# A change to a kernel

A Trainium2 kernel in raw Bass. Each change is traced through the code before it is run; then its result is given, and at the end why.

## The inputs

From the reference program:

~~~python
kernel_name = 'mk_flamingo_gated_d1_seqx_r4_2958f5'
~~~

The reference program's inputs, by name, type and shape:

~~~text
x: float32 [16, 256, 256]
ctx_1024: float32 [16, 256, 256]
g_xattn: float32 [1]
g_ffn: float32 [1]
L0_xattn_igate_w: float32 [8, 768]
L0_xattn_igate_b: float32 [8]
L0_xattn_fgate_w: float32 [8, 768]
L0_xattn_fgate_b: float32 [8]
L0_xattn_ln_scale: float32 [256]
L0_ffn_gate_w: float32 [256, 8]
L0_ffn_ew1: float32 [8, 256, 512]
L0_ffn_ew2: float32 [8, 256, 512]
L0_ffn_ew3: float32 [8, 512, 256]
L0_ffn_sw1: float32 [256, 512]
L0_ffn_sw2: float32 [256, 512]
L0_ffn_sw3: float32 [512, 256]
~~~

## The kernel

This version passes the check below. Parts that the changes do not touch are left out, as marked.

~~~python
from contextlib import ExitStack
import concourse.bass as bass
from concourse import mybir
F32 = mybir.dt.float32
F16 = mybir.dt.float16
BF16 = mybir.dt.bfloat16
I32 = mybir.dt.int32
U32 = mybir.dt.uint32
ALU = mybir.AluOpType
ACT = mybir.ActivationFunctionType
AX = mybir.AxisListType
P = 128
LN_EPS = 1e-5
DEN_EPS = 1e-6
MASKED = -1e30
def at(n, count=1):
    return bass.ds(n, count)
def wait_from(eng, sem, value):
    if isinstance(value, int) and value <= 0:
        return
    eng.wait_ge(sem, value)
class Steps:
    def __init__(self, eng, sem, base=0):
        self.eng, self.sem, self.base, self.n = eng, sem, base, 0
    def then(self, instruction):
        instruction.then_inc(self.sem, 1)
        self.n += 1
        self.eng.wait_ge(self.sem, self.base + self.n)
def stepped(eng, unroll, total, step):
    for u in range(unroll):
        step(u, u, 0)
    with eng.Fori(1, total // unroll) as i:
        for u in range(unroll):
            step(unroll * i + u, u, i)
def looped(eng, unroll, first, end, step):
    with eng.Fori(0, (end - first) // unroll) as i:
        for u in range(unroll):
            step(unroll * i + (first + u), (first + u) % unroll, i + (first + u) // unroll)
def flamingo_block(nc, x, ctx_in, g_xattn, g_ffn, igate_w, igate_b, fgate_w, fgate_b, ln_scale,
                   gate_w, ew1, ew2, ew3, sw1, sw2, sw3, out):
# ... lines 41 to 46 stand in the diff
    TT = B * TPB
    C = D // P
    HPC = NH // C
    BH = B * NH
    assert BH == P and DH == 32 and HID == 4 * P and TPB == 2
    QK_SCALE = DH ** -0.5
    KH = HID // P
    PIECE = C * HID
    PIECES = 3 * (E + 1)
    TOP = 2
    NT = (TOP * TT * P + E * (P - 1)) // P
    ROW = 2 * D + 32
    es = ExitStack()
    with es:
        def sb(name, shape, dt, stack=es):
            return stack.enter_context(nc.sbuf_tensor(name, shape, dt))
        def sem(name):
            return es.enter_context(nc.semaphore(name))
# ... lines 65 to 67 left out
        qk = nc.dram_tensor("qk_split", [B, 2, 2, NH, DH, S], F16, kind="Internal").ap()
        slots = nc.dram_tensor("slots", [NT * P, ROW // 2], U32, kind="Internal").ap()
        am = nc.dram_tensor("gate_parts", [3, 2, BH, S], BF16, kind="Internal").ap()
        ident = sb("ident", [P, P], F32)
        ident_h = sb("ident_h", [P, P], F16)
# ... lines 73 to 75 left out
        xs = sb("xs", [P, TT, D], F32)
        half = sb("half", [P, TT], F32)
        small = sb("small", [P, 8, TT], F32)
        mean = sb("mean", [P, TT], F32)
        rstd = sb("rstd", [P, TT], F32)
        stats = sb("stats", [P, TT, 6], F32)
        gains = sb("gains", [P, 2], F32)
        gains_in = sb("gains_in", [P, 2], F32)
        ps = es.enter_context(nc.psum_tensor("ps", [P, 8, 512], F32))
        early = ExitStack()
        with early:
# ... lines 87 to 93 stand in the diff
            gw_tmp = sb("gw_tmp", [P, C, 2 * NH], F32, early)
            c_raw = sb("c_raw", [P, 4, TPB, D], F32, early)
            qn = sb("qn", [P, 2, TPB, D], F32, early)
            split = sb("split", [P, 2, 2, 2, C, S], F16, early)
            g_tok = sb("g_tok", [P, TPB, 2, BH], F32, early)
            bias = sb("bias", [P, 2], F32, early)
            ones = sb("ones", [P, S], F32, early)
            zf = sb("zf", [P, S], F32, early)
            zt = sb("zt", [P, S], F32, early)
            lf = sb("lf", [P, S], F32, early)
            cs = sb("cs", [P, S], F32, early)
            am32 = sb("am32", [P, 2, S], F32, early)
            am_r = sb("am_r", [P, 2, S], F32, early)
            am_p = sb("am_p", [P, 3, 2, S], BF16, early)
            nd = sb("nd", [P, S], F32, early)
            en_h = sb("en_h", [P, S], F32, early)
            en = sb("en", [P, TPB, BH], F32, early)
            ks = sb("ks", [3 * DH, 2, NH, S], F16, early)
            qs = sb("qs", [3 * DH, 2, NH, S], F16, early)
            a_rows = sb("a_rows", [6, 2, NH, S], BF16, early)
# ... lines 114 to 120 stand in the diff
        xr = xr_w[:].bitcast(F16)
        stage = sb("stage", [P, 2, PIECE], F32)
        xt = sb("xt", [P, 2, 2 * D], F16)
        slot_i = sb("slot_i", [P, TOP, TT], U32)
        tile_e = sb("tile_e", [P, NT], I32)
        routing = ExitStack()
        with routing:
            xn = sb("xn", [P, 2, D], F32, routing)
            rg = sb("rg", [P, C, E], F32, routing)
            rg16 = sb("rg16", [P, 2, C, E], F16, routing)
# ... lines 131 to 148 left out
        rows = rows_w[:].bitcast(F16)
        act_g = sb("act_g", [P, 2, HID], F32)
        hid = sb("hid", [P, 2, HID], F32)
        hid_t = sb("hid_t", [P, 2, 2, HID], F16)
        y = sb("y", [P, 2, D], F32)
        meta = xr_w[:, :, D:ROW // 2].bitcast(F32)
        gates_ps = ps[:, 4, :].rearrange("p (t g n) -> p t g n", t=TPB, g=2)
        x_in = [sem(f"x_in{u}") for u in range(4)]
        c_in = [sem(f"c_in{u}") for u in range(4)]
        gw_in, vec_in = sem("gw_in"), sem("vec_in")
        consts, pool_step, half_set = sem("consts"), sem("pool_step"), sem("half_set")
        gw_tr, gw_ready = sem("gw_tr"), sem("gw_ready")
        var_ready, rstd_ready = sem("var_ready"), sem("rstd_ready")
        qn_ready, q_tr, k_tr, hi_ready, lo_ready = (sem(n) for n in ("qn_ready", "q_tr", "k_tr", "hi_ready", "lo_ready"))
        split_out = [sem(f"split_out{u}") for u in range(2)]
        gates_done, v_ready = sem("gates_done"), sem("v_ready")
        g_copied, g_tr, exp_ready, ln_ready, nabs_ready = (sem(n) for n in ("g_copied", "g_tr", "exp_ready", "ln_ready", "nabs_ready"))
        nd_ready, en_ready, en_tr, en_tok = (sem(n) for n in ("nd_ready", "en_ready", "en_tr", "en_tok"))
# ... lines 167 to 175 stand in the diff
        xn_ready, xhi_ready, xlo_ready, row_tr, row_copied, logits_done = (
            sem(n) for n in ("xn_ready", "xhi_ready", "xlo_ready", "row_tr", "row_copied", "logits_done"))
        lg_read, gap_ready, gap_exp, hot_ready, ranks_done = (
            sem(n) for n in ("lg_read", "gap_ready", "gap_exp", "hot_ready", "ranks_done"))
        dve_e, routed, meta_set, scattered = sem("dve_e"), sem("routed"), sem("meta_set"), sem("scattered")
        stage_in = [sem(f"stage_in{u}") for u in range(2)]
        rows_in = [sem(f"rows_in{u}") for u in range(4)]
        piece_hi, piece_lo = sem("piece_hi"), sem("piece_lo")
        x_tr, xt_ready, up1, up2, silu, hid_ready, hid_tr, hid_hi, hid_lo, down_done = (
            sem(n) for n in ("x_tr", "xt_ready", "up1", "up2", "silu", "hid_ready", "hid_tr", "hid_hi", "hid_lo",
                             "down_done"))
        y_ready, y_out = sem("y_ready"), [sem(f"y_out{u}") for u in range(2)]
        ye_ready, add_turn, added = sem("ye_ready"), sem("add_turn"), sem("added")
        block = es.enter_context(nc.Block())
        @block.sync
        def _(sp):
            def load_x(b, u, i):
                wait_from(sp, x_in[u], 16 * i)
                sp.dma_start(xs[:, at(TPB * b, TPB)], x_v[:, at(TPB * b, TPB)]).then_inc(x_in[u], 16)
            def load_ctx(b, u, i):
                wait_from(sp, k_tr, b - 3)
                wait_from(sp, v_ready, b - 3)
                sp.dma_start(c_raw[:, u], c_v[:, at(TPB * b, TPB)]).then_inc(c_in[u], 16)
            stepped(sp, 4, B, load_x)
            stepped(sp, 4, B, load_ctx)
            sp.wait_ge(am_out, 16)
# ... lines 202 to 208 stand in the diff
                                     qk[at(b), which, part].rearrange("o h d s -> d (o h) s")).then_inc(heads_in[u], 16)
                sp.dma_start(m_rows[0:3, u], am[:, 0, at(NH * b, NH), :]).then_inc(heads_in[u], 16)
                sp.dma_start(a_rows[3:6, u], am[:, 1, at(NH * b, NH), :]).then_inc(heads_in[u], 16)
            stepped(sp, 2, B, load_heads)
            def load_piece(src, slot):
                sp.dma_start(stage[:, slot], src).then_inc(stage_in[slot], 16)
            def expert_piece(e, m):
# ... lines 216 to 222 stand in the diff
            for k in (3, 4):
                sp.wait_ge(piece_lo, k - 1)
                load_piece(expert_piece(0, k - 3), k % 2)
            def store_shared(n, p):
                sp.wait_ge(y_ready, n + 1)
                sp.dma_start(out_v[:, at(n)], y[:, p:p + 1]).then_inc(y_out[p], 16)
            def shared_turn(n, u, e, m):
                store_shared(n - 1, (u - 1) % 2)
                sp.wait_ge(piece_lo, n + 3)
                load_piece(expert_piece(e, m), u % 2)
            with sp.Fori(0, 3) as i:
# ... lines 234 to 239 left out
            sp.wait_ge(scattered, 16 * TOP * TT)
            def load_rows(k, u, i):
                wait_from(sp, added, 16 * (k - 3))
                sp.dma_start(rows_w[:, u], slots[at(P * k, P), :]).then_inc(rows_in[u], 16)
# ... lines 244 to 247 left out
            looped(sp, 4, 4, NT - 3, load_rows)
            for k in range(NT - 3, NT):
                load_rows(k, k % 4, k // 4)
            sp.wait_ge(added, 16 * NT)
        @block.gpsimd
        def _(pool):
            order = Steps(pool, pool_step)
            pool.dma_start(gw_rows[0:NH, :], igate_w).then_inc(gw_in, 16)
            pool.dma_start(gw_rows[NH:2 * NH, :], fgate_w).then_inc(gw_in, 16)
            pool.dma_start(gains_in[:, 0:1], g_xattn.unsqueeze(0).partition_broadcast(P)).then_inc(vec_in, 16)
            pool.dma_start(gains_in[:, 1:2], g_ffn.unsqueeze(0).partition_broadcast(P)).then_inc(vec_in, 16)
            pool.dma_start(ln_gain[:], ln_scale.unsqueeze(0).partition_broadcast(P)).then_inc(vec_in, 16)
            for b in range(B):
                pool.dma_start(bias[NH * b:NH * (b + 1), 0:1], igate_b.unsqueeze(1)).then_inc(vec_in, 16)
                pool.dma_start(bias[NH * b:NH * (b + 1), 1:2], fgate_b.unsqueeze(1)).then_inc(vec_in, 16)
# ... lines 263 to 270 left out
            nc.gpsimd.tensor_copy(ident_b[:], ident[:]).then_inc(consts, 1)
            order.then(nc.gpsimd.memset(earlier[:], 1.0))
            order.then(nc.gpsimd.affine_select(out=earlier[:], in_=earlier[:], compare_op=ALU.is_ge, fill=0.0,
                                               base=-1, pattern=[[1, P]], channel_multiplier=-1))
            nc.gpsimd.memset(ones_b[:], 1.0)
            order.then(nc.gpsimd.memset(pad_row[:], 0))
            nc.gpsimd.iota(pad_row[:, D + E:D + E + 1].bitcast(I32), pattern=[[0, 1]], base=TT * P,
                           channel_multiplier=1).then_inc(pad_set, 1)
            pool.wait_ge(pad_set, 1)
            pool.dma_start(slots.rearrange("(t p) r -> p t r", p=P),
                           pad_row[:].unsqueeze(1).broadcast_to([P, NT, ROW // 2])).then_inc(pad_out, 16)
            pool.dma_start(out[TT * P:TT * P + P, :], pad_row[:, 0:D].bitcast(F32)).then_inc(pad_out, 16)
            nc.gpsimd.memset(half[:], -0.5).then_inc(half_set, 1)
# ... lines 284 to 304 stand in the diff
                order.then(nc.gpsimd.iota(count_i[:, 0:columns], pattern=pattern, base=base, channel_multiplier=0))
                order.then(nc.gpsimd.tensor_copy(dst, count_i[:, 0:columns]))
            number(rev[:], E, [[-1, E]], E)
            number(thresh[:], TT, [[P, TT]], 0)
            number(count_f[:], NT, [[1, NT]], 0)
            nc.gpsimd.memset(ones_t[:], 1.0).then_inc(numbers, 1)
            reciprocal_root(3)
            order.then(nc.gpsimd.memset(meta, 0.0))
            nc.gpsimd.iota(xr_w[:, :, D + E:D + E + 1].bitcast(I32), pattern=[[P, TT], [0, 1]], base=0,
                           channel_multiplier=1).then_inc(meta_set, 1)
# ... lines 315 to 324 left out
            def add_rows(k, u, i):
# ... lines 326 to 328 left out
                nc.gpsimd.indirect_dma_start(
                    out=out, out_offset=bass.IndirectOffsetOnAxis(
                        ap=rows_w[:, u, D + E:D + E + 1], axis=0),
                    in_=y[:, u % 2], in_offset=None, compute_op=ALU.add).then_inc(added, 16)
# ... lines 333 to 337 left out
        @block.scalar
        def _(act):
            act.wait_ge(vec_in, 16 * (3 + 2 * B))
            nc.scalar.activation(gains[:], gains_in[:], ACT.Tanh).then_inc(tanh_ready, 1)
# ... lines 342 to 345 left out
            def high(b, u, i):
# ... lines 347 to 350 left out
                nc.scalar.activation(split[:, p, 0, 0], ps[:, p], ACT.Copy).then_inc(hi_ready, 1)
                act.wait_ge(k_tr, b + 1)
                nc.scalar.activation(split[:, p, 1, 0], ps[:, 2 + p], ACT.Copy).then_inc(hi_ready, 1)
                if not isinstance(b, int) or b > 0:
                    store_split(b - 1, 1 - p)
            stepped(act, 4, B, high)
            store_split(B - 1, (B - 1) % 2)
            act.wait_ge(nabs_ready, 1)
            nc.scalar.activation(zt[:], zt[:], ACT.Exp).then_inc(exp_ready, 1)
            act.wait_ge(exp_ready, 1)
# ... lines 361 to 374 stand in the diff
                                     ACT.Copy).then_inc(piece_hi, 1)
            for k in range(3):
                piece_high(k, k % 2, k // 2)
            def copy_rows(n, p):
                act.wait_ge(row_tr, n + 1)
                wait_from(act, logits_done, n - 1)
                nc.scalar.activation(xt[:, p], ps[:, p, 0:D].bitcast(F16), ACT.Copy).then_inc(row_copied, 1)
            def row_high(n, p, i):
                act.wait_ge(xn_ready, n + 1)
                nc.scalar.activation(xr[:, at(n), 0:D].rearrange("p o d -> p (o d)"), xn[:, p], ACT.Copy).then_inc(xhi_ready, 1)
                if not isinstance(n, int) or n > 0:
                    copy_rows(n - 1, 1 - p)
            stepped(act, 2, TT, row_high)
            copy_rows(TT - 1, (TT - 1) % 2)
            act.wait_ge(gap_ready, 1)
            nc.scalar.activation(top[:, 4], top[:, 3], ACT.Exp).then_inc(gap_exp, 1)
            def copy_x(n, p):
                act.wait_ge(x_tr, n + 1)
                wait_from(act, up2, n - 1)
                nc.scalar.activation(xt[:, p], ps[:, 7, 0:D].bitcast(F16), ACT.Copy).then_inc(xt_ready, 1)
            def gate_silu(n, p):
                act.wait_ge(up1, n + 1)
                wait_from(act, hid_ready, n - 1)
                nc.scalar.activation(act_g[:, p], ps[:, p], ACT.Silu).then_inc(silu, 1)
            def hid_high(n, p):
                act.wait_ge(hid_tr, n + 1)
                wait_from(act, down_done, n - 1)
                nc.scalar.activation(hid_t[:, p, 0], ps[:, 4], ACT.Copy).then_inc(hid_hi, 1)
            def expert_y(k, u, i):
# ... lines 404 to 406 left out
                if isinstance(k, int) and k < 2:
                    act.wait_ge(y_out[k], 16 * (TT // 2))
                wait_from(act, added, 16 * (k - 1))
                nc.scalar.activation(y[:, u % 2], ps[:, 5, 0:D], ACT.Copy,
                                     scale=rows_w[:, u, D:D + E].bitcast(F32)[:, at(e)]).then_inc(ye_ready, 1)
# ... lines 412 to 438 left out
        def _(dve):
# ... lines 440 to 446 left out
            nc.vector.tensor_tensor(gw[:, :, 1], gw_sum[:], gw[:, :, 0], ALU.subtract).then_inc(gw_ready, 1)
            def layer_stats(n):
# ... lines 449 to 452 left out
                nc.vector.tensor_scalar(mean[:], small[:, 0], 0.5, None, ALU.mult)
                order.then(nc.vector.scalar_tensor_tensor(small[:, 3], small[:, 1], 0.25, small[:, 1], ALU.mult, ALU.mult))
                order.then(nc.vector.scalar_tensor_tensor(small[:, 4], small[:, 2], 1.0 / D, small[:, 3], ALU.mult, ALU.add))
                nc.vector.tensor_scalar(small[:, 6], small[:, 4], LN_EPS, None, ALU.add).then_inc(var_ready, 1)
                dve.wait_ge(rstd_ready, n)
            def x_stats(b, u, i):
                dve.wait_ge(x_in[u], 16 * i + 16)
                for t in range(TPB):
                    nc.vector.bn_stats(stats[:, at(TPB * b + t)], xs[:, at(TPB * b + t)])
            stepped(dve, 4, B, x_stats)
            order.then(nc.vector.memset(small[:, 7], 0.0))
            layer_stats(1)
            def queries(b, u, i):
                p = u % 2
                wait_from(dve, q_tr, b - 1)
                for t in range(TPB):
                    n = TPB * b + t
                    last = nc.vector.tensor_scalar(qn[:, p, t], xs[:, at(n)].rearrange("p o d -> p (o d)"),
                                                   mean[:, at(n)], rstd[:, at(n)], ALU.subtract, ALU.mult)
                last.then_inc(qn_ready, 1)
            def low(b, u, i):
                p = u % 2
                for w in range(2):
                    dve.wait_ge(hi_ready, 2 * b + w + 1)
                    nc.vector.tensor_tensor(split[:, p, w, 1].rearrange("p c s -> p (c s)"), ps[:, 2 * w + p],
                                            split[:, p, w, 0].rearrange("p c s -> p (c s)"),
                                            ALU.subtract).then_inc(lo_ready, 1)
# ... lines 480 to 482 left out
            stepped(dve, 4, B, queries_and_low)
            dve.wait_ge(gates_done, B)
            nc.vector.tensor_copy(g_tok[:].rearrange("p t g n -> p (t g n)"), ps[:, 4]).then_inc(g_copied, 1)
            dve.wait_ge(g_tr, 1)
            dve.wait_ge(vec_in, 16 * (3 + 2 * B))
            ig, fg = ps[:, 5, 0:S], ps[:, 5, S:2 * S]
            order.then(nc.vector.tensor_scalar(zf[:], fg, bias[:, 1:2], None, ALU.add))
            order.then(nc.vector.scalar_tensor_tensor(zt[:], zf[:], -1.0, zf[:], ALU.mult, ALU.min))
            nc.vector.tensor_scalar(zf[:], zf[:], 0.0, None, ALU.min).then_inc(nabs_ready, 1)
            dve.wait_ge(ln_ready, 1)
            order.then(nc.vector.tensor_tensor(lf[:], zf[:], zt[:], ALU.subtract))
            order.then(nc.vector.tensor_tensor_scan(cs[:], ones[:], lf[:], 0.0, ALU.mult, ALU.add))
            order.then(nc.vector.scalar_tensor_tensor(am32[:, 1], ig, bias[:, 0:1], cs[:], ALU.add, ALU.subtract))
            order.then(nc.vector.tensor_tensor_scan(lf[:], am32[:, 1], am32[:, 1], -3e38, ALU.max, ALU.max))
            nc.vector.tensor_tensor(nd[:], cs[:], lf[:], ALU.add).then_inc(nd_ready, 1)
            order.then(nc.vector.tensor_scalar(am32[:, 0], lf[:], -1.0, None, ALU.mult))
            order.then(nc.vector.tensor_copy(am_p[:, 0], am32[:]))
            order.then(nc.vector.tensor_tensor(am_r[:], am32[:], am_p[:, 0], ALU.subtract))
            order.then(nc.vector.tensor_copy(am_p[:, 1], am_r[:]))
# ... lines 502 to 547 stand in the diff
            nc.vector.tensor_tensor(rg16[:, 1], rg[:], rg16[:, 0], ALU.subtract).then_inc(rg_ready, 1)
            def piece_low(k, slot):
                dve.wait_ge(piece_hi, k + 1)
                nc.vector.tensor_tensor(w16[:, at(k), 1].rearrange("p o n -> p (o n)"), stage[:, slot],
                                        w16[:, at(k), 0].rearrange("p o n -> p (o n)"), ALU.subtract).then_inc(piece_lo, 1)
            for k in range(3):
                piece_low(k, k % 2)
            def row_low(n, p):
                dve.wait_ge(xhi_ready, n + 1)
                nc.vector.tensor_tensor(xr[:, at(n), D:2 * D].rearrange("p o d -> p (o d)"), xn[:, p],
                                        xr[:, at(n), 0:D].rearrange("p o d -> p (o d)"), ALU.subtract).then_inc(xlo_ready, 1)
            def normalise(n, p, i):
                wait_from(dve, xlo_ready, n - 1)
                nc.vector.tensor_scalar(xn[:, p], xs[:, at(n)].rearrange("p o d -> p (o d)"), mean[:, at(n)],
                                        rstd[:, at(n)], ALU.subtract, ALU.mult).then_inc(xn_ready, 1)
                if not isinstance(n, int) or n > 0:
                    row_low(n - 1, 1 - p)
            stepped(dve, 2, TT, normalise)
# ... lines 566 to 568 left out
            by_tile = lambda a: a.unsqueeze(2).broadcast_to([P, TT, E])
            by_expert = lambda a: a.unsqueeze(1).broadcast_to([P, TT, E])
            nc.vector.tensor_copy(lg[:].rearrange("p t e -> p (t e)"), ps[:, 6, 0:TT * E]).then_inc(lg_read, 1)
            dve.wait_ge(lg_read, 1)
            def pick(k, values, best):
                order.then(nc.vector.tensor_reduce(top[:, best], values[:], AX.X, ALU.max))
                order.then(nc.vector.tensor_tensor(tmp[:], values[:], by_tile(top[:, best]), ALU.is_equal))
                order.then(nc.vector.tensor_tensor(tmp[:], tmp[:], by_expert(rev[:]), ALU.mult))
# ... lines 577 to 579 left out
            order.then(nc.vector.scalar_tensor_tensor(lg[:], hot[:, 0], -3e38, lg[:], ALU.mult, ALU.add))
            pick(1, lg, 1)
            nc.vector.tensor_tensor(hot_b[:], hot[:, 0], hot[:, 1], ALU.add).then_inc(hot_ready, 1)
            nc.vector.tensor_tensor(top[:, 3], top[:, 1], top[:, 0], ALU.subtract).then_inc(gap_ready, 1)
            dve.wait_ge(gap_exp, 1)
            order.then(nc.vector.tensor_scalar(top[:, 5], top[:, 4], 1.0, None, ALU.add))
            order.then(nc.vector.reciprocal(top[:, 6], top[:, 5]))
            order.then(nc.vector.tensor_scalar(top[:, 6], top[:, 6], gains[:, 1:2], None, ALU.mult))
            order.then(nc.vector.tensor_tensor(top[:, 7], top[:, 4], top[:, 6], ALU.mult))
            order.then(nc.vector.tensor_tensor(tmp[:], hot[:, 0], by_tile(top[:, 6]), ALU.mult))
            order.then(nc.vector.tensor_tensor(pos[:], hot[:, 1], by_tile(top[:, 7]), ALU.mult))
            dve.wait_ge(meta_set, 1)
            nc.vector.tensor_tensor(meta[:, :, 0:E], tmp[:], pos[:], ALU.add).then_inc(meta_set, 1)
            dve.wait_ge(ranks_done, 1)
            before = ps[:, 6, 0:TT * E].rearrange("p (t e) -> p t e", e=E)
            totals = ps[:, 6, TT * E:2 * TT * E].rearrange("p (t e) -> p t e", e=E)
            for e in range(E):
                last = nc.vector.tensor_tensor_scan(cum[:, :, e], ones_t[:], totals[:, :, e], 0.0, ALU.mult, ALU.add)
# ... lines 598 to 616 left out
            def hid_product(n, p):
# ... lines 618 to 620 left out
                nc.vector.tensor_tensor(hid[:, p], act_g[:, p], ps[:, 2 + p], ALU.mult).then_inc(hid_ready, 1)
            def hid_low(n, p):
                dve.wait_ge(hid_hi, n + 1)
                nc.vector.tensor_tensor(hid_t[:, p, 1], ps[:, 4], hid_t[:, p, 0], ALU.subtract).then_inc(hid_lo, 1)
            def shared_y(n, p, half):
                dve.wait_ge(down_done, n + 1)
                wait_from(dve, y_out[p], 16 * half)
                nc.vector.scalar_tensor_tensor(y[:, p], ps[:, 5, 0:D], gains[:, 1:2],
                                               xs[:, at(n)].rearrange("p o d -> p (o d)"),
                                               ALU.mult, ALU.add).then_inc(y_ready, 1)
# ... lines 631 to 653 left out
        @block.tensor
        def _(pe):
            pe.wait_ge(consts, 1)
            pe.wait_ge(gw_in, 32)
            for k in range(6):
                last = nc.tensor.transpose(ps[:, 5, 2 * NH * k:2 * NH * (k + 1)], gw_rows[:, P * k:P * (k + 1)],
                                           ident[0:2 * NH, 0:2 * NH])
            last.then_inc(gw_tr, 1)
            pe.wait_ge(gw_ready, 1)
            def gate_products(b, p):
                pe.wait_ge(lo_ready, 2 * b + 2)
                for t in range(TPB):
                    terms = [(w, l, c, g) for w in range(2) for c in range(C) for l, g in ((0, 0), (0, 1), (1, 0))]
                    for k, (w, l, c, g) in enumerate(terms):
                        last = nc.tensor.matmul(gates_ps[:, t, :, at(NH * b, NH)], split[:, p, w, l, c, P * t:P * (t + 1)],
                                                gw[:, w, g, c, :].rearrange("p (g h) -> p g h", g=2),
                                                start=k == 0, stop=k == len(terms) - 1)
                last.then_inc(gates_done, 1)
            def turn(b, u, i):
                p = u % 2
                wait_from(pe, lo_ready, 2 * b - 2)
                for done, src, bank in ((q_tr, qn[:, p], p), (k_tr, c_raw[:, u], 2 + p)):
                    if bank < 2:
# ... lines 677 to 679 left out
                    for t in range(TPB):
                        for c in range(C):
                            last = nc.tensor.transpose(ps[:, bank, S * c + P * t:S * c + P * (t + 1)],
                                                       src[:, t, P * c:P * (c + 1)], ident[:])
                    last.then_inc(done, 1)
                if not isinstance(b, int) or b > 0:
                    gate_products(b - 1, 1 - p)
            stepped(pe, 4, B, turn)
            gate_products(B - 1, (B - 1) % 2)
            pe.wait_ge(g_copied, 1)
            for g in range(2):
                for t in range(TPB):
                    last = nc.tensor.transpose(ps[:, 5, S * g + P * t:S * g + P * (t + 1)], g_tok[:, t, g, :], ident[:])
            last.then_inc(g_tr, 1)
            pe.wait_ge(en_ready, 1)
            for t in range(TPB):
                last = nc.tensor.transpose(ps[:, 6, P * t:P * (t + 1)], en_h[:, P * t:P * (t + 1)], ident[:])
            last.then_inc(en_tr, 1)
            pe.wait_ge(consts, 2)
            pe.wait_ge(v_ready, B)
# ... lines 700 to 707 stand in the diff
                    bank = ps[:, 2 * q + j]
                    nc.tensor.matmul(bank[:, 0:S], a_rows[:, u, h, 0:P], m_rows[:, u, h, :], start=True, stop=False,
                                     skip_group_check=True)
                    nc.tensor.matmul(bank[:, S:S + P], a_rows[:, u, h, P:S], m_rows[:, u, h, P:S], start=False,
                                     stop=False, skip_group_check=True)
                    for k in (0, 2):
                        last = nc.tensor.matmul(bank[:, P * k:P * (k + 1)], ident_b[:], causal[:], start=False,
                                                stop=True, skip_group_check=True)
# ... lines 716 to 750 stand in the diff
                view = ps[:, bank, 0:D].bitcast(F16)
                for k in range(2 * C):
                    last = nc.tensor.transpose(view[:, P * k:P * (k + 1)], src[:, P * k:P * (k + 1)], ident_h[:])
                return last
            def logits(n, p):
                pe.wait_ge(row_copied, n + 1)
                terms = [(c, a, g) for c in range(C) for a, g in SPLIT]
                for k, (c, a, g) in enumerate(terms):
                    last = nc.tensor.matmul(ps[:, 6, at(E * n, E)], xt[:, p, D * a + P * c:D * a + P * (c + 1)],
                                            rg16[:, g, c, :], start=k == 0, stop=k == len(terms) - 1)
                last.then_inc(logits_done, 1)
            def row_turn(n, p, i):
                pe.wait_ge(xlo_ready, n + 1)
                wait_from(pe, row_copied, n - 1)
                transpose_rows(p, xr[:, at(n), 0:2 * D].rearrange("p o d -> p (o d)")).then_inc(row_tr, 1)
                if not isinstance(n, int) or n > 0:
                    logits(n - 1, 1 - p)
            stepped(pe, 2, TT, row_turn)
# ... lines 769 to 771 left out
            nc.tensor.matmul(ps[:, 6, 0:TT * E], earlier[:], hot_b[:].rearrange("p t e -> p (t e)"), start=True, stop=True)
            nc.tensor.matmul(ps[:, 6, TT * E:2 * TT * E], ones_b[:], hot_b[:].rearrange("p t e -> p (t e)"), start=True,
# ... lines 774 to 777 left out
            def turn_own(n):
                turn_x(n, xr[:, at(n), 0:2 * D].rearrange("p o d -> p (o d)"))
            def turn_slots(k, u, i):
                pe.wait_ge(rows_in[u], 16 * i + 16)
                turn_x(TT + k, rows[:, u, 0:2 * D])
            def up(n, p, piece):
                pe.wait_ge(xt_ready, n + 1)
                wait_from(pe, hid_ready, n - 1)
                for m, done in ((0, up1), (1, up2)):
                    terms = [(c, a, g) for c in range(C) for a, g in SPLIT]
                    for k, (c, a, g) in enumerate(terms):
                        w = w16[:, at(piece + m), g, HID * c:HID * (c + 1)].rearrange("p o n -> p (o n)")
                        last = nc.tensor.matmul(ps[:, 2 * m + p], xt[:, p, D * a + P * c:D * a + P * (c + 1)], w,
                                                start=k == 0, stop=k == len(terms) - 1)
                    last.then_inc(done, 1)
            def down(n, p, piece):
                pe.wait_ge(hid_lo, n + 1)
                terms = [(c, a, g) for c in range(KH) for a, g in SPLIT]
                for k, (c, a, g) in enumerate(terms):
                    w = w16[:, at(piece + 2), g, D * c:D * (c + 1)].rearrange("p o n -> p (o n)")
                    last = nc.tensor.matmul(ps[:, 5, 0:D], hid_t[:, p, a, P * c:P * (c + 1)], w,
                                            start=k == 0, stop=k == len(terms) - 1)
                last.then_inc(down_done, 1)
            def turn_hid(n, p):
                pe.wait_ge(hid_ready, n + 1)
                wait_from(pe, hid_lo, n)
                for c in range(KH):
                    last = nc.tensor.transpose(ps[:, 4, P * c:P * (c + 1)], hid[:, p, P * c:P * (c + 1)], ident[:])
                last.then_inc(hid_tr, 1)
# ... lines 807 to 828 left out
            def expert_step(k, u, i):
                first, last = (isinstance(k, int) and k == n for n in (0, NT - 1))
# ... lines 831 to 874 left out
~~~

## The check

Each version is built for the chip and then run in the instruction-level simulator with its race detector on. The run must end, and the outputs must be finite and agree with the reference within bounds. A version can fail by a data race, a semaphore race, a deadlock, NaN or inf, wrong values, a read of memory that it has not written, or a refusal by the build. The simulator fills memory that was never written with NaN and refuses most reads of bytes that still belong to an earlier tile. The race detector takes semaphore waits and drains, with what follows from them, as order. Queue order serves between TensorE's matmuls and transposes, except in the row-tile case below; on another engine it does not order a compute instruction's write after an earlier compute instruction's read, whatever the distance. It also counts as data races, when nothing orders them, two engines on one PSUM bank and 32-partition quadrant, reads included; two matmuls from different row tiles of one tiling mode into one bank and quadrant; and two Pool instructions in which different Q7 cores both read or both write the same 16 partitions, the cores being counted from each operand's start partition. A wait on an engine's compute instruction covers its earlier compute instructions. Most reads of SBUF or PSUM bytes last written under another tensor's name are refused, padding included.

## Change 1, to the kernel above

~~~diff
--- before.py
+++ after.py
@@ -41,6 +41,7 @@
     B, S, D = x.shape
     NH = igate_w.shape[0]
     DH = D // NH
+    VW = DH + 2
     E = gate_w.shape[1]
     HID = ew1.shape[2]
     TPB = S // P
@@ -87,7 +88,7 @@
             ln_gain = sb("ln_gain", [P, D], F32, early)
             ident_b = sb("ident_b", [P, P], BF16, early)
             causal = sb("causal", [P, P], BF16, early)
-            v_ext = sb("v_ext", [P, TT, NH, DH + 1], F32, early)
+            v_ext = sb("v_ext", [P, 2, TT, NH, VW], F16, early)
             gw_rows = sb("gw_rows", [2 * NH, 3 * D], F32, early)
             gw_sum = sb("gw_sum", [P, 2, C, 2 * NH], F32, early)
             gw = sb("gw", [P, 2, 2, C, 2 * NH], F16, early)
@@ -114,7 +115,9 @@
             m_rows = sb("m_rows", [6, 2, NH, S], BF16, early)
             decay = sb("decay", [P, 2, 2, 3 * P], F32, early)
             cmat = sb("cmat", [P, 2, 2, 3 * P], F32, early)
-            den = sb("den", [P, 2, TPB, NH], F32, early)
+            c16 = sb("c16", [P, NH // 2, 2, 2, 3 * P], F16, early)
+            den = sb("den", [P, 2, TPB, NH // 2], F32, early)
+            offset = sb("offset", [P, TT], F32, early)
             hbuf = sb("hbuf", [P, TT, D], F32, early)
         w16 = sb("w16", [P, PIECES, 2, PIECE], F16)
         xr_w = sb("xr", [P, TT, ROW // 2], U32)
@@ -167,9 +170,11 @@
         am_ready, am_out = sem("am_ready"), sem("am_out")
         dve_a, dve_b, dve_c, dve_d = (sem(f"dve_{n}") for n in "abcd")
         heads_in = [sem(f"heads_in{u}") for u in range(2)]
-        arg_ready, s_ready, decay_ready, c_ready, h_ready, h_read = (
-            sem(n) for n in ("arg_ready", "s_ready", "decay_ready", "c_ready", "h_ready", "h_read"))
-        h_stats = sem("h_stats")
+        arg_ready, s_ready, decay_ready, c_ready, c_hi, c_lo, h_ready, h_read = (
+            sem(n) for n in ("arg_ready", "s_ready", "decay_ready", "c_ready", "c_hi", "c_lo", "h_ready", "h_read"))
+        gain_set = sem("gain_set")
+        h_stats, v_hi, offset_ready, h_norm, h_gained = (
+            sem(n) for n in ("h_stats", "v_hi", "offset_ready", "h_norm", "h_gained"))
         tanh_ready = sem("tanh_ready")
         pad_set, pad_out = sem("pad_set"), sem("pad_out")
         rg_in, rg_ready, numbers, floats = sem("rg_in"), sem("rg_ready"), sem("numbers"), sem("floats")
@@ -202,7 +207,7 @@
             sp.wait_ge(split_out[0], 16 * (B // 2))
             sp.wait_ge(split_out[1], 16 * (B // 2))
             def load_heads(b, u, i):
-                wait_from(sp, h_ready, NH // 2 * (b - 1))
+                wait_from(sp, s_ready, NH * (b - 1))
                 for dst, which, parts in ((qs, 0, (0, 1, 0)), (ks, 1, (0, 0, 1))):
                     for r, part in enumerate(parts):
                         sp.dma_start(dst[DH * r:DH * (r + 1), u],
@@ -216,7 +221,7 @@
                 w, chunks = ((ew1, C), (ew2, C), (ew3, KH))[m]
                 return w[at(e)].rearrange("e (c p) n -> p (e c) n", c=chunks)
             sp.wait_ge(h_ready, NH // 2 * B)
-            sp.wait_ge(dve_d, 3 * TT)
+            sp.wait_ge(dve_d, B)
             for k, w in enumerate((sw1, sw2, sw3)):
                 wait_from(sp, piece_lo, k - 1)
                 load_piece(w.rearrange("(c p) n -> p c n", p=P), k % 2)
@@ -284,21 +289,38 @@
             pool.wait_ge(half_set, 1)
             nc.gpsimd.memset(a_rows[:], 1.0)
             nc.gpsimd.memset(m_rows[:], 1.0)
-            nc.gpsimd.memset(v_ext[:, :, :, DH:DH + 1], 1.0).then_inc(consts, 1)
+            nc.gpsimd.memset(v_ext[:, 0, :, :, DH:VW], 1.0)
+            nc.gpsimd.memset(v_ext[:, 1, :, :, DH:VW], 0.0).then_inc(consts, 1)
             def reciprocal_root(n):
                 pool.wait_ge(var_ready, n)
                 nc.gpsimd.tensor_tensor(rstd[:], small[:, 6], half[:], ALU.pow).then_inc(rstd_ready, 1)
             reciprocal_root(1)
             def values(b, u, i):
                 pool.wait_ge(c_in[u], 16 * i + 16)
-                nc.gpsimd.tensor_copy(v_ext[:, at(TPB * b, TPB), :, 0:DH],
-                                      c_raw[:, u].rearrange("p t (h d) -> p t h d", h=NH)).then_inc(v_ready, 1)
+                v = c_raw[:, u].rearrange("p t (h d) -> p t h d", h=NH)
+                v_high, v_low = (v_ext[:, k, at(TPB * b, TPB), :, 0:DH] for k in range(2))
+                nc.gpsimd.tensor_copy(v_high, v).then_inc(v_hi, 1)
+                pool.wait_ge(v_hi, b + 1)
+                nc.gpsimd.tensor_tensor(v_low, v, v_high, ALU.subtract).then_inc(v_ready, 1)
             stepped(pool, 4, B, values)
             pool.wait_ge(am_ready, 1)
             pool.dma_start(am.rearrange("a k n s -> n a k s"), am_p[:]).then_inc(am_out, 16)
+            def mixed_low(b, u, i):
+                for pair in range(NH // 2):
+                    pool.wait_ge(c_hi, NH // 2 * b + pair + 1)
+                    nc.gpsimd.tensor_tensor(c16[:, pair, 1], cmat[:, pair % 2], c16[:, pair, 0],
+                                            ALU.subtract).then_inc(c_lo, 1)
+            stepped(pool, 2, B, mixed_low)
             reciprocal_root(2)
+            def gain(b, u, i):
+                h_b = hbuf[:, at(TPB * b, TPB)]
+                pool.wait_ge(h_norm, b + 1)
+                nc.gpsimd.tensor_tensor(h_b, h_b, ln_gain[:].unsqueeze(1).broadcast_to([P, TPB, D]),
+                                        ALU.mult).then_inc(h_gained, 1)
+            pool.wait_ge(gain_set, 1)
+            stepped(pool, 2, B, gain)
             pool.wait_ge(h_ready, NH // 2 * B)
-            pool.wait_ge(dve_d, 3 * TT)
+            pool.wait_ge(dve_d, B)
             for c in range(C):
                 pool.dma_start(rg[:, c], gate_w[P * c:P * (c + 1), :]).then_inc(rg_in, 16)
             def number(dst, columns, pattern, base):
@@ -361,14 +383,30 @@
             nc.scalar.activation(zt[:], zt[:], ACT.Ln, bias=1.0).then_inc(ln_ready, 1)
             act.wait_ge(nd_ready, 1)
             nc.scalar.activation(en_h[:], nd[:], ACT.Exp, scale=-1.0).then_inc(en_ready, 1)
-            def decays(b, u, i):
+            def decays(n, q):
+                act.wait_ge(arg_ready, n + 1)
+                wait_from(act, c_ready, 2 * (n - 1))
+                nc.scalar.activation(decay[:, q], ps[:, 2 * q:2 * q + 2, 0:3 * P], ACT.Exp).then_inc(decay_ready, 1)
+            def mixed_high(n, pair):
+                act.wait_ge(c_ready, 2 * n + 2)
+                wait_from(act, h_ready, n - 3)
+                nc.scalar.activation(c16[:, pair, 0], cmat[:, pair % 2], ACT.Copy).then_inc(c_hi, 1)
+            def decays_and_high(b, u, i):
                 for pair in range(NH // 2):
                     n = NH // 2 * b + pair
-                    q = pair % 2
-                    act.wait_ge(arg_ready, n + 1)
-                    wait_from(act, c_ready, n - 1)
-                    nc.scalar.activation(decay[:, q], ps[:, 2 * q:2 * q + 2, 0:3 * P], ACT.Exp).then_inc(decay_ready, 1)
-            stepped(act, 2, B, decays)
+                    decays(n, pair % 2)
+                    if pair or not isinstance(b, int) or b > 0:
+                        mixed_high(n - 1, (pair - 1) % (NH // 2))
+            stepped(act, 2, B, decays_and_high)
+            mixed_high(NH // 2 * B - 1, NH // 2 - 1)
+            act.wait_ge(offset_ready, 1)
+            def normal(b, u, i):
+                for t in range(TPB):
+                    h_n = hbuf[:, at(TPB * b + t)].rearrange("p o d -> p (o d)")
+                    last = nc.scalar.activation(h_n, h_n, ACT.Identity, bias=offset[:, at(TPB * b + t)],
+                                                scale=rstd[:, at(TPB * b + t)])
+                last.then_inc(h_norm, 1)
+            stepped(act, 2, B, normal)
             def piece_high(k, slot, turn):
                 act.wait_ge(stage_in[slot], 16 * turn + 16)
                 nc.scalar.activation(w16[:, at(k), 0].rearrange("p o n -> p (o n)"), stage[:, slot],
@@ -502,46 +540,69 @@
             order.then(nc.vector.tensor_tensor(am32[:], am_r[:], am_p[:, 1], ALU.subtract))
             nc.vector.tensor_copy(am_p[:, 2], am32[:]).then_inc(am_ready, 1)
             dve.wait_ge(en_tr, 1)
-            nc.vector.tensor_copy(en[:].rearrange("p t n -> p (t n)"), ps[:, 6, 0:S]).then_inc(en_tok, 1)
+            nc.vector.tensor_scalar(en[:].rearrange("p t n -> p (t n)"), ps[:, 6, 0:S], DEN_EPS, None,
+                                    ALU.add).then_inc(en_tok, 1)
             dve.wait_ge(en_tok, 1)
-            def mix(b, u, i):
-                chain = Steps(dve, dve_c, 4 * b)
-                for pair in range(NH // 2):
-                    n = NH // 2 * b + pair
-                    q = pair % 2
-                    dve.wait_ge(decay_ready, n + 1)
-                    dve.wait_ge(s_ready, n + 1)
-                    wait_from(dve, h_ready, n - 1)
-                    nc.vector.scalar_tensor_tensor(cmat[:, q], ps[:, 4:6, 0:3 * P], QK_SCALE, decay[:, q],
+            def mix(n, q):
+                dve.wait_ge(decay_ready, n + 1)
+                wait_from(dve, c_lo, n - 1)
+                for j in range(2):
+                    dve.wait_ge(s_ready, 2 * n + j + 1)
+                    nc.vector.scalar_tensor_tensor(cmat[:, q, j], ps[:, 4 + j, 0:3 * P], QK_SCALE, decay[:, q, j],
                                                    ALU.mult, ALU.mult).then_inc(c_ready, 1)
-                dve.wait_ge(h_ready, NH // 2 * (b + 1))
-                h_ps = ps[:, 6:8, 0:NH * (DH + 1)].rearrange("p t (h e) -> p t h e", h=NH)
-                chain.then(nc.vector.scalar_tensor_tensor(den[:, 0], h_ps[:, :, :, DH], -1.0, en[:, :, at(NH * b, NH)],
-                                                          ALU.mult, ALU.max))
-                chain.then(nc.vector.tensor_tensor(den[:, 1], h_ps[:, :, :, DH], den[:, 0], ALU.max))
-                chain.then(nc.vector.tensor_scalar(den[:, 1], den[:, 1], DEN_EPS, None, ALU.add))
-                chain.then(nc.vector.reciprocal(den[:, 0], den[:, 1]))
-                nc.vector.tensor_tensor(hbuf[:, at(TPB * b, TPB)].rearrange("p t (h d) -> p t h d", h=NH),
-                                        h_ps[:, :, :, 0:DH],
-                                        den[:, 0].unsqueeze(3).broadcast_to([P, TPB, NH, DH]),
+            def divide(b, side):
+                m = 2 * b + side
+                chain = Steps(dve, dve_c, 4 * m)
+                dve.wait_ge(h_ready, 2 * (m + 1))
+                h_ps = ps[:, 6 + side, 0:TPB * (NH // 2) * (DH + 1)].rearrange("p (t h e) -> p t h e", t=TPB, h=NH // 2)
+                h_sb = hbuf[:, at(TPB * b, TPB)].rearrange("p t (h d) -> p t h d", h=NH)
+                heads = slice(NH // 2 * side, NH // 2 * (side + 1))
+                chain.then(nc.vector.tensor_copy(den[:, 0], h_ps[:, :, :, DH]))
+                chain.then(nc.vector.scalar_tensor_tensor(den[:, 1], den[:, 0], -1.0, den[:, 0], ALU.mult, ALU.max))
+                chain.then(nc.vector.scalar_tensor_tensor(
+                    den[:, 0], den[:, 1], DEN_EPS, en[:, :, at(NH * b + NH // 2 * side, NH // 2)], ALU.add, ALU.max))
+                chain.then(nc.vector.reciprocal(den[:, 1], den[:, 0]))
+                nc.vector.tensor_tensor(h_sb[:, :, heads], h_ps[:, :, :, 0:DH],
+                                        den[:, 1].unsqueeze(3).broadcast_to([P, TPB, NH // 2, DH]),
                                         ALU.mult).then_inc(h_read, 1)
-                dve.wait_ge(h_read, b + 1)
+            def head_stats(b):
+                dve.wait_ge(h_read, 2 * b + 2)
                 for t in range(TPB):
                     last = nc.vector.bn_stats(stats[:, at(TPB * b + t)], hbuf[:, at(TPB * b + t)])
                 last.then_inc(h_stats, 1)
-            stepped(dve, 2, B, mix)
+            def mix_and_divide(b, u, i):
+                later = not isinstance(b, int) or b > 0
+                for pair in range(NH // 2):
+                    mix(NH // 2 * b + pair, pair % 2)
+                    if later and pair % 2 == 0:
+                        divide(b - 1, pair // 2)
+                    if later and pair == NH // 2 - 1:
+                        head_stats(b - 1)
+            stepped(dve, 2, B, mix_and_divide)
+            for side in range(2):
+                divide(B - 1, side)
+            head_stats(B - 1)
             dve.wait_ge(h_stats, B)
+            dve.wait_ge(tanh_ready, 1)
+            nc.vector.tensor_scalar(ln_gain[:], ln_gain[:], gains[:, 0:1], None, ALU.mult).then_inc(gain_set, 1)
             layer_stats(2)
-            dve.wait_ge(tanh_ready, 1)
-            order.then(nc.vector.tensor_scalar(ln_gain[:], ln_gain[:], gains[:, 0:1], None, ALU.mult))
-            def residual(n, u, i):
-                chain = Steps(dve, dve_d, 3 * n)
-                h_n = hbuf[:, at(n)].rearrange("p o d -> p (o d)")
-                x_n = xs[:, at(n)].rearrange("p o d -> p (o d)")
-                chain.then(nc.vector.scalar_tensor_tensor(h_n, h_n, mean[:, at(n)], ln_gain[:], ALU.subtract, ALU.mult))
-                chain.then(nc.vector.scalar_tensor_tensor(x_n, h_n, rstd[:, at(n)], x_n, ALU.mult, ALU.add))
-                chain.then(nc.vector.bn_stats(stats[:, at(n)], x_n))
-            stepped(dve, 2, TT, residual)
+            nc.vector.scalar_tensor_tensor(offset[:], mean[:], -1.0, rstd[:], ALU.mult, ALU.mult).then_inc(offset_ready, 1)
+            def residual(b):
+                x_b = xs[:, at(TPB * b, TPB)]
+                dve.wait_ge(h_gained, b + 1)
+                nc.vector.tensor_tensor(x_b, x_b, hbuf[:, at(TPB * b, TPB)], ALU.add).then_inc(dve_d, 1)
+            def x1_stats(b):
+                dve.wait_ge(dve_d, b + 1)
+                for t in range(TPB):
+                    last = nc.vector.bn_stats(stats[:, at(TPB * b + t)], xs[:, at(TPB * b + t)])
+                last.then_inc(h_stats, 1)
+            def residual_and_stats(b, u, i):
+                residual(b)
+                if not isinstance(b, int) or b > 0:
+                    x1_stats(b - 1)
+            stepped(dve, 2, B, residual_and_stats)
+            x1_stats(B - 1)
+            dve.wait_ge(h_stats, 2 * B)
             layer_stats(3)
             dve.wait_ge(rg_in, 16 * C)
             order.then(nc.vector.tensor_copy(rg16[:, 0], rg[:]))
@@ -700,8 +761,10 @@
             pe.wait_ge(lo_ready, 2 * B)
             pe.wait_ge(am_ready, 1)
             pe.wait_ge(en_tok, 1)
-            def exponents(b, u, pair):
+            def exponents(b, u, turn, pair):
                 n, q = NH // 2 * b + pair, pair % 2
+                if pair == 0:
+                    pe.wait_ge(heads_in[u], 8 * 16 * (turn + 1))
                 wait_from(pe, decay_ready, n - 1)
                 for j in range(2):
                     h = 2 * pair + j
@@ -716,35 +779,48 @@
                 last.then_inc(arg_ready, 1)
             def scores(b, u, pair):
                 n = NH // 2 * b + pair
-                wait_from(pe, c_ready, n)
                 for j in range(2):
                     h = 2 * pair + j
+                    wait_from(pe, c_ready, 2 * n - 1 + j)
                     nc.tensor.matmul(ps[:, 4 + j, 0:S], ks[:, u, h, 0:P], qs[:, u, h, :], start=True, stop=True)
-                    last = nc.tensor.matmul(ps[:, 4 + j, S:S + P], ks[:, u, h, P:S], qs[:, u, h, P:S], start=True, stop=True)
-                last.then_inc(s_ready, 1)
-            def heads(b, u, pair):
-                n, q = NH // 2 * b + pair, pair % 2
-                pe.wait_ge(c_ready, n + 1)
-                if pair == 0:
-                    wait_from(pe, h_read, b)
+                    nc.tensor.matmul(ps[:, 4 + j, S:S + P], ks[:, u, h, P:S], qs[:, u, h, P:S], start=True,
+                                     stop=True).then_inc(s_ready, 1)
+            def heads(b, pair):
+                n, side = NH // 2 * b + pair, pair // 2
+                pe.wait_ge(c_lo, n + 1)
+                if pair % 2 == 0:
+                    wait_from(pe, h_read, 2 * b + side - 1)
+                bank = ps[:, 6 + side, 0:TPB * (NH // 2) * (DH + 1)].rearrange("p (t h e) -> p t h e", t=TPB, h=NH // 2)
                 for j in range(2):
                     h = 2 * pair + j
-                    cols = slice((DH + 1) * h, (DH + 1) * (h + 1))
-                    v0, v1 = (v_ext[:, at(TPB * b + t), h, :].rearrange("p o e -> p (o e)") for t in range(TPB))
-                    nc.tensor.matmul(ps[:, 6, cols], cmat[:, q, j, 0:P], v0, start=True, stop=True)
-                    nc.tensor.matmul(ps[:, 7, cols], cmat[:, q, j, P:S], v0, start=True, stop=False)
-                    last = nc.tensor.matmul(ps[:, 7, cols], cmat[:, q, j, S:S + P], v1, start=False, stop=True)
+                    for t, blocks in ((0, ((0, 0),)), (1, ((1, 0), (2, 1)))):
+                        terms = [(block, kt, a, g) for block, kt in blocks for a, g in ((0, 0), (0, 1), (1, 0))]
+                        for k, (block, kt, a, g) in enumerate(terms):
+                            last = nc.tensor.matmul(
+                                bank[:, t, h % (NH // 2), :], c16[:, pair, a, j, P * block:P * (block + 1)],
+                                v_ext[:, g, at(TPB * b + kt), h, 0:DH + 1].rearrange("p o e -> p (o e)"),
+                                start=k == 0, stop=k == len(terms) - 1)
                 last.then_inc(h_ready, 1)
-            def attend(b, u, i):
-                pe.wait_ge(heads_in[u], 8 * 16 * (i + 1))
-                exponents(b, u, 0)
-                scores(b, u, 0)
+            def attend(b, u, i, first=False, last=False):
                 for pair in range(NH // 2):
-                    if pair + 1 < NH // 2:
-                        exponents(b, u, pair + 1)
-                        scores(b, u, pair + 1)
-                    heads(b, u, pair)
-            stepped(pe, 2, B, attend)
+                    ahead = (b, u, i, pair + 1) if pair < NH // 2 - 1 else None if last else (b + 1, 1 - u, i + u, 0)
+                    if ahead:
+                        exponents(*ahead)
+                    if pair >= 2 or not first:
+                        heads(b if pair >= 2 else b - 1, (pair - 2) % (NH // 2))
+                    if ahead:
+                        scores(ahead[0], ahead[1], ahead[3])
+            exponents(0, 0, 0, 0)
+            scores(0, 0, 0)
+            attend(0, 0, 0, first=True)
+            attend(1, 1, 0)
+            with pe.Fori(1, B // 2 - 1) as i:
+                for u in range(2):
+                    attend(2 * i + u, u, i)
+            attend(B - 2, 0, B // 2 - 1)
+            attend(B - 1, 1, B // 2 - 1, last=True)
+            for pair in (2, 3):
+                heads(B - 1, pair)
             pe.wait_ge(rg_ready, 1)
             SPLIT = ((0, 0), (0, 1), (1, 0))
             def transpose_rows(bank, src):
~~~

### Trace

1. Hunks in order.
- VW = DH + 2.
- `v_ext` becomes fp16 `[P, 2, TT, NH, VW]`.
- New `c16` (four pair slots, hi/lo) and `offset`; `den` halves its heads.
- Semaphores `c_hi, c_lo, gain_set, v_hi, offset_ready, h_norm, h_gained` are added.
- SP: `load_heads` waits on `s_ready`; `dve_d` target becomes B.
- Pool: two memsets, a `values` split, `mixed_low`, `gain`.
- ACT: `mixed_high` and `normal`.
- DVE: `mix` per head, `divide` per bank half, residual per batch.
- PE: waits in `exponents` and `scores`, `heads` laid out one bank per side, `attend` made into a two-pair-lag pipeline.

2. Sizes. The loop `for k in range(6)` over 3·D columns of `gw_rows` gives D = 256, so NH = 8, B = 16, TT = 32, S = 256, and there are four pairs per batch. `heads` uses 2·4·33 = 264 fp32 columns, under the 512 of a bank.

3. Space. Growth: `v_ext` 33792 → 34816, `c16` 4·2·2·384·2 = 12288, `offset` 128, `den` −64; about 13.4 KB. The printed early tiles total about 168.3 KB, and the outer ones (`xs` 32768, identities, `small`, `stats`, the pad row and masks) about 37.3 KB. The sum of 205.6 thousand bytes lies some 7 KB under about 212,800. The declarations on lines 73 to 75 are left out, so that is an estimate.

4. Values. Ones go to `v_ext[:, 0, ..., DH:VW]`, zeros to the low half, and `consts` rises on the second memset; PE waits `consts` 2 and `v_ready` B. Columns 0:32 come from the copy and the subtract, which waits `v_hi` b+1. Does PE read column 33? It reads `0:DH + 1`, so 32 is its last. `c_raw` reload waits `v_ready`, now on the subtract, which is the last Pool reader.

5. `load_heads` slot reuse. Batch 2 waits `s_ready` 8; each batch yields 4·2 = 8. The eighth increment is on the last scores matmul of batch 0, and exponents of pair 3 precede it on PE, so `a_rows` and `m_rows` are read too. `heads` does not read these buffers. Batch 15 waits 112 = batches 0..13. `heads_in[u]` gains 128 per batch and cannot gain the next 128 before the wait is passed.

6. `attend` indices. Calls: exponents and scores (0,0); attend(0) looks ahead to pairs 1, 2, 3 and then batch 1 with u = 1, turn 0+0. attend(1) goes to batch 2, u = 0, turn 0+1 = 1. Loop i = 1..6 covers batches 2..13; batch 13 (i=6, u=1) looks ahead to 14 with turn 7. Batch 14 → 15, turn 7. Heads: batch 0 does pairs 0, 1; each later attend starts with the previous batch's 2, 3; the tail does (15,2), (15,3). All 64 run once.

7. Banks 4 and 5. `scores` for (n,j) waits `c_ready` 2n−1+j, exactly the increment of mix (n−1,j). At n=1, j=0: 1. At n=5, j=1: 10 = 2·4+2. DVE waits `s_ready` 2n+j+1. A DVE read of bank 5 beside a PE write of bank 4 is different banks. Banks 0..3: exponents wait `decay_ready` n−1, meaning pair n−2, the previous user, was read.

8. `decay` and `cmat`. ACT writes decay slot n%2 after `c_ready` 2(n−1), pairs up to n−2. Mix writes cmat slot n%2 after `c_lo` n−1, pairs up to n−2; Pool's subtract came after ACT's `c_hi`, so both readers are finished.

9. `c16`. ACT writes slot pair after `c_ready` 2n+2 and `h_ready` n−3, so heads n−4 are done. Pool writes the low half after `c_hi` n+1, and inherits that order. PE waits `c_lo` n+1. Pair 0 of batch b triggers `mixed_high(n - 1, 3)`, with cmat[1], slot 3: right for n−1. The tail call covers pair 63.

10. Is there a wait cycle? PE runs exponents(n+1), heads(n−2), scores(n+1). heads(n−2) needs mixed_high(n−2), which follows decays(n−1), whose exponents are already issued. scores(n+1) needs mix(n), which needs decays(n), scores(n) and `c_lo` n−1. DVE inserts divide(b−1,0) after mix(4b): it needs `h_ready` 4b−2, heads up to 4b−3, issued before scores(4b). divide(b−1,1) follows mix(4b+2) and needs `h_ready` 4b; heads(4b−1) is issued just before scores(4b+2). No cycle, the tail included: divide(15,1) wants 64.

11. Banks 6 and 7. heads(4b) waits `h_read` 2b−1, the count of divide(b−1,0); heads(4b+2) waits 2b, divide(b−1,1). For b=1 these are 1 and 2. The other bank is being written during a divide. Start flags: each (t,h) group finishes before the next begins, and by the Trainium skill's PSUM page `first_mm` clears bits but not data, so the finished columns stay. Blocks 0, 1, 2 with kt 0, 0, 1 match the three 128-column areas of `cmat`.

12. `divide` reuse of `den`. The second operation writes `den[:, 1]`, which the previous divide's multiply reads; queue order alone would not serve. The preceding `chain.then` waits on this divide's tensor_copy, and that covers the earlier multiply. `den[:, 0]` was last read by the waited reciprocal. `dve_c` rises 4 per divide, base 4m. Formula: max(|n|+eps, en+eps), since `en` already carries `DEN_EPS`; same as before. Each operation has at most one PSUM tensor input.

13. Normalisation. `offset` = −mean·rstd; mean is covered by the `rstd_ready` wait. ACT waits `offset_ready`, which covers all hbuf writes and bn_stats reads, and rstd through DVE's wait. ACT.Identity takes scale and bias as [P,1]. Pool waits `gain_set`, then `h_norm` b+1; DVE waits `h_gained` b+1. Pool's root(2) precedes `gain` and waits `var_ready` 2, raised after `gain_set`; no circle. Operands start at partition 0 and stay in SBUF.

14. Third statistics. `residual` raises `dve_d` once per batch; x1_stats(b) waits b+1; `h_stats` reaches 32 = 2B. mean and rstd are rewritten only after the last `h_gained`, so ACT's reads of rstd are past. SP and Pool wait `dve_d` 16, the last reader of `hbuf`, before reusing the early space; `h_ready` 64 closes `c16` and `v_ext`. x1_stats touches only outer tiles.

15. Values. hi·hi + hi·lo + lo·hi drops about 2^-22 relative; decays are stabilised, so fp16 range suffices. `layer_stats` and the `order` setup are partly left out; removing one `order.then` shifts only its own running count.

16. Weighing. No certain or schedule-dependent fault appears. The riskiest new access is Pool's write of `c16[:, pair, 1]` against heads of n−4, closed by `wait_from(act, h_ready, n - 3)` ahead of `c_hi`. Residual doubt is in unseen lines and space. The forecast is a pass.

Verdict before the run: it passes the check (chance of passing: 88 in 100).

### Result

The version passed the check.

## Why change 1 passed

A near version deadlocked:

~~~text
DeadlockException: Deadlock detected!
simulate(): machine quiescent with 11 timeline(s) still parked — deadlock:
  The program has branches, so an instruction said to be still to come may never run.
  Core 0: PL is stuck at I-797 (DMACopy, kernel.py:325): dve_d (Sem140) is 16 and must be >= 32. Everything found on this core that adds to it has run; DVE I-2940 (TensorTensor, kernel.py:593) is the last in program order.
  Core 0: SP is stuck at I-296 (DMACopy, kernel.py:219): dve_d (Sem140) is 16 and must be >= 32. Everything found on this core that adds to it has run; DVE I-2940 (TensorTensor, kernel.py:593) is the last in program order.
[cut]
~~~

From that version to this one:

~~~diff
--- before.py
+++ after.py
@@ -222,5 +222,5 @@
                 return w[at(e)].rearrange("e (c p) n -> p (e c) n", c=chunks)
             sp.wait_ge(h_ready, NH // 2 * B)
-            sp.wait_ge(dve_d, 2 * B)
+            sp.wait_ge(dve_d, B)
             for k, w in enumerate((sw1, sw2, sw3)):
                 wait_from(sp, piece_lo, k - 1)
@@ -321,5 +321,5 @@
             stepped(pool, 2, B, gain)
             pool.wait_ge(h_ready, NH // 2 * B)
-            pool.wait_ge(dve_d, 2 * B)
+            pool.wait_ge(dve_d, B)
             for c in range(C):
                 pool.dma_start(rg[:, c], gate_w[P * c:P * (c + 1), :]).then_inc(rg_in, 16)
~~~

The change replaces a residual that raised `dve_d` three times per tile, awaited as `3 * TT`, by one that raises it once per batch: `nc.vector.tensor_tensor(x_b, x_b, hbuf[:, at(TPB * b, TPB)], ALU.add).then_inc(dve_d, 1)`. With B = 16, `stepped` calls `residual` for batches 0 to 15, so the semaphore ends at 16. The other printed consumer, `x1_stats`, waits b + 1 and needs at most 16.

SP and Pool must therefore wait for no more than B, and `wait_ge(dve_d, B)` in both meets that. A smaller target would let them reuse the early space while `hbuf` is still to be read (not run); a larger one is never met.

The near version shows the latter. It waits for `2 * B` = 32 on both engines, and the message says so: `dve_d (Sem140) is 16 and must be >= 32`, with SP and PL stuck at DMACopy instructions and the DVE TensorTensor I-2940 the last to add. The two lines that differ are exactly those two waits.

The rule comes from the code's count and the message: a wait whose target exceeds all increments is never satisfied. Of the two semaphores that the residual loop raises, `h_stats` is the one that reaches 32, raised 16 times by `head_stats` and 16 by `x1_stats`.

The trace in hindsight. The forecast was right. Step 14 decided it: `dve_d` rises once per batch, so 16 meets both changed waits, while `h_stats` reaches 32. The recounts agree: `s_ready` 8 per batch and 112 for batch 15, `h_ready` 64, `c_ready` 10 for pair 5 with j = 1, and early tiles of 168264 bytes. Step 3 and the setup remarks of step 15 rested on left-out lines. The simulator pass settles the doubts on space in the build and on left-out setup lines, but it settles nothing about the chip.

To carry over. When a change alters how many increments a loop makes on a semaphore, recount the total and compare it with every wait on it, on all engines, including the ones far from the loop.
